# A change to a kernel

A Trainium2 kernel in raw Bass. Each change is traced through the code before it is run; then its result is given, and at the end why.

## The inputs

From the reference program:

~~~python
kernel_name = 'mk_vit_tower_cls_d2_tok_img256_r4_4430fb'
~~~

The reference program's inputs, by name, type and shape:

~~~text
x: float32 [32, 1, 224, 224]
cls_tok: float32 [1, 1, 64]
L0_tok_W: float32 [64, 49]
L0_tok_b: float32 [64]
L0_tok_pos: float32 [1, 1024, 64]
L0_attn_wq: float32 [64, 64]
L0_attn_wk: float32 [64, 64]
L0_attn_wv: float32 [64, 64]
L0_attn_wa: float32 [64, 128]
L0_attn_wg: float32 [64, 64]
L0_attn_wo: float32 [64, 64]
L0_attn_gn_weight: float32 [64]
L0_attn_gn_bias: float32 [64]
L0_attn_bias: float32 [64]
L0_ffn_attention_mask: float32 [8, 1, 1, 1024]
L0_ffn_wr: float32 [64, 1]
L0_ffn_br: float32 [1]
L0_ffn_w1: float32 [64, 256]
L0_ffn_b1: float32 [256]
L0_ffn_w2: float32 [256, 64]
L0_ffn_b2: float32 [64]
L1_attn_W_ih: float32 [64, 64]
L1_attn_W_hh: float32 [64, 64]
L1_attn_b_ih: float32 [64]
L1_attn_b_hh: float32 [64]
L1_ffn_ln1_w: float32 [64]
L1_ffn_ln2_w: float32 [64]
L1_ffn_wq: float32 [64, 64]
L1_ffn_wk: float32 [32, 64]
L1_ffn_wv: float32 [32, 64]
L1_ffn_wo: float32 [64, 64]
L1_ffn_router_w: float32 [8, 64]
L1_ffn_w1: float32 [8, 170, 64]
L1_ffn_w2: float32 [8, 64, 170]
L1_ffn_w3: float32 [8, 170, 64]
~~~

## The kernel

This version passes the check below. Parts that the changes do not touch are left out, as marked.

~~~python
import numpy as np
import concourse.bass as bass
from concourse import mybir
from contextlib import ExitStack
F32 = mybir.dt.float32
BF16 = mybir.dt.bfloat16
ALU = mybir.AluOpType
ACT = mybir.ActivationFunctionType
AX = mybir.AxisListType
B = 32
D = 64
T = 1025
CH = 257
HP = 2 * CH
TP = 2 * HP
PD = 49
KSEL = 511
NH, NKV, HD = 4, 2, 16
TB, NTB = 114, 9
SB, NSB = 128, 8
TC, NTC = 342, 3
TQ = TC * NTC
NE, HID = 8, 170
NTL = -(-NE * HID // 128)
RB = 103
# ... lines 26 to 28 left out
TERMS = [(0, 0), (0, 1), (1, 0), (1, 1), (0, 2), (2, 0)]
NT = len(TERMS)
# ... lines 31 to 35 left out
    def sb(self, ctx, name, shape, dt=F32):
        return ctx.enter_context(self.nc.sbuf_tensor(name, shape, dt))
    def ps(self, ctx, name, shape, dt=F32):
        return ctx.enter_context(self.nc.psum_tensor(name, shape, dt))
    def sem(self, name):
        self.used.append(self.sems.enter_context(self.nc.semaphore(name)))
        return self.used[-1]
# ... lines 43 to 50 left out
def wait_alone(eng, sem, value, passed):
    eng.wait_ge(sem, value)
    eng.sem_inc(passed, 1)
def mm2(nc, out, lhsT, rhs, start=True, stop=True):
    for c in range(2):
        last = nc.tensor.matmul(out[:, c, 0:CH], lhsT, rhs[:, c, :], start=start, stop=stop)
    return last
# ... lines 58 to 74 left out
def embed_phase(nc, P, A, H):
    with ExitStack() as c:
# ... lines 77 to 86 left out
        with nc.Block() as block:
            @block.sync
            def _(sp):
                with sp.Fori(0, B // 2) as j:
# ... lines 91 to 95 left out
            def _(pe):
                pe.sem_inc(patch_free, 2)
                with pe.Fori(0, B // 2) as j:
                    for k in range(2):
# ... lines 100 to 102 left out
                        last = mm2(nc, emb[k], wtok[:], patch[k])
                        last.then_inc(emb_ready, 1)
# ... lines 105 to 107 left out
            def _(dve):
                nc.vector.tensor_scalar(pos[0:64, 1:HP], pos[0:64, 1:HP], tokb[0:64, 0:1], None, ALU.add)
                nc.vector.tensor_scalar(pos[64:128, :], pos[64:128, :], tokb[64:128, 0:1], None,
                                        ALU.add).then_inc(posb_ready, 1)
# ... lines 112 to 114 left out
                with dve.Fori(0, B // 2) as j:
                    for k in range(2):
                        i = 2 * j + k
                        dve.wait_ge(emb_ready, i + 1)
                        nc.vector.tensor_tensor(H[:, i, :, :], emb[k][:, :, 0:CH], pos2,
                                                ALU.add).then_inc(emb_free, 1)
def norm_phase(nc, P, name, cst, src, dst, eps, centre, spill=None):
    with ExitStack() as c:
# ... lines 123 to 130 left out
        with nc.Block() as block:
# ... lines 132 to 137 left out
            def _(pe):
                with pe.Fori(0, B // 2) as j:
# ... lines 140 to 150 left out
            def _(act):
                act.preload_act_table_set("natural_log_exp_and_others")
                act.sem_inc(var_read, 2)
                with act.Fori(0, B // 2) as j:
# ... lines 155 to 161 left out
                    for k in range(2):
                        i = 2 * j + k
                        act.wait_ge(var_ready, i + 1)
                        nc.scalar.activation(lg[k][:], var[k][:, :, 0:CH], ACT.Ln, bias=eps).then_inc(var_read, 1)
# ... lines 166 to 171 left out
            def _(dve):
                dve.sem_inc(normed, 2)
                with dve.Fori(0, B // 2) as j:
                    for k in range(2):
# ... lines 176 to 178 left out
                        nc.vector.tensor_tensor(dst[:, i, :, :], left, rs[k][:], ALU.mult).then_inc(normed, 1)
def gate_phase(nc, P, A, H, XN):
    with ExitStack() as c:
# ... lines 182 to 189 left out
        with nc.Block() as block:
            @block.tensor
            def _(pe):
                pe.wait_ge(wo_scaled, 1)
                with pe.Fori(0, B // 2) as j:
# ... lines 195 to 203 left out
            def _(act):
                act.preload_act_table_set("silu_and_others")
                with act.Fori(0, B // 2) as j:
# ... lines 207 to 211 left out
            def _(dve):
                nc.vector.tensor_scalar(wo[:], wo[:], gnb[:, 0:1], None, ALU.mult).then_inc(wo_scaled, 1)
                dve.sem_inc(y_added, 2)
                with dve.Fori(0, B // 2) as j:
                    for k in range(2):
                        i = 2 * j + k
                        dve.wait_ge(y_ready, i + 1)
                        nc.vector.scalar_tensor_tensor(H[:, i, :, :], y[k][:, :, 0:CH], ab[:, 0:1], H[:, i, :, :],
                                                       ALU.add, ALU.add).then_inc(y_added, 1)
def token_weight_phase(nc, P, A, XN, wr_rows):
    with ExitStack() as c:
# ... lines 223 to 228 left out
        with nc.Block() as block:
            @block.tensor
            def _(pe):
                with pe.Fori(0, B // 2) as j:
# ... lines 233 to 237 left out
            def _(act):
# ... lines 239 to 241 left out
                with act.Fori(0, B // 2) as j:
# ... lines 243 to 249 left out
            def _(sp):
                with sp.Fori(0, B // 2) as j:
# ... lines 252 to 260 left out
def top_phase(nc, P, wr_rows, sel_rows):
    with ExitStack() as c:
        w = P.sb(c, "top_w", [B, TP])
# ... lines 264 to 267 left out
        with nc.Block() as block:
# ... lines 269 to 275 left out
            def _(dve):
# ... lines 277 to 279 left out
                with dve.Fori(0, (KSEL + 1) // 8) as r:
# ... lines 281 to 287 left out
                nc.vector.tensor_tensor(w[:, 0:T], left[:, 0:T], w[:, 0:T], ALU.mult).then_inc(step, 1)
                nc.vector.memset(w[:, T:TP], 0.0).then_inc(step, 1)
def mlp_phase(nc, P, A, H, XN, sel_rows):
    with ExitStack() as c:
# ... lines 292 to 302 left out
        with nc.Block() as block:
            @block.sync
            def _(sp):
                with sp.Fori(0, B // 2) as j:
# ... lines 307 to 314 left out
            def _(pe):
                with pe.Fori(0, B // 2) as j:
# ... lines 317 to 321 left out
                    for k in range(2):
# ... lines 323 to 325 left out
                        for m in range(4):
                            last = mm2(nc, y[k], w2[:, m, :], act_out[k][:, m, :, :], m == 0, m == 3)
                        last.then_inc(y_ready, 1)
            @block.scalar
            def _(act):
                act.preload_act_table_set("gelu_apprx_tanh_and_others")
                act.sem_inc(gelu_ready, 2)
                with act.Fori(0, B // 2) as j:
# ... lines 334 to 340 left out
            def _(pool):
                with pool.Fori(0, B // 2) as j:
                    for k in range(2):
                        i = 2 * j + k
                        nc.gpsimd.tensor_tensor(H[:, i, :, :], H[:, i, :, :], XN[:, i, :, :], op=ALU.add)\
                            .then_inc(r_ready, 1)
            @block.vector
            def _(dve):
                dve.sem_inc(y_read, 2)
                dve.sem_inc(t_ready, 2)
                with dve.Fori(0, B // 2) as j:
                    for k in range(2):
# ... lines 353 to 356 left out
                        nc.vector.scalar_tensor_tensor(tmp[k][:], y[k][:, :, 0:CH], b2[:, 0:1], sel[k][:],
                                                       ALU.add, ALU.mult).then_inc(y_read, 1)
                    for k in range(2):
# ... lines 360 to 362 left out
                        nc.vector.tensor_tensor(H[:, i, :, :], H[:, i, :, :], tmp[k][:], ALU.add).then_inc(t_ready, 1)
                dve.wait_ge(t_ready, B + 2)
def rnn_phase(nc, P, A, H, XN):
    with ExitStack() as c:
# ... lines 367 to 373 left out
        with nc.Block() as block:
            @block.tensor
            def _(pe):
                with pe.Fori(0, B // 2) as j:
# ... lines 378 to 386 left out
            def _(act):
                act.preload_act_table_set("exp_and_others")
                act.wait_ge(bias_ready, 1)
                with act.Fori(0, B // 2) as j:
# ... lines 391 to 398 left out
            def _(dve):
                nc.vector.tensor_tensor(bih[:], bih[:], bhh[:], ALU.add).then_inc(bias_ready, 1)
# ... lines 401 to 403 left out
                with dve.Fori(0, B // 2) as j:
                    for k in range(2):
# ... lines 406 to 408 left out
                        nc.vector.tensor_tensor(H[:, i, :, :], H[:, i, :, :], hid[k][:], ALU.add).then_inc(added, 1)
def qkv_phase(nc, P, A, HN, cst, parts_d, va_d):
    NQK = (NH + NKV) * HD
    with ExitStack() as c:
        wq = P.sb(c, "wqkv", [128, 2, 2, 128])
        ln1 = P.sb(c, "ln1", [128, 1])
        cos, sin = P.sb(c, "cos", [NQK, TP]), P.sb(c, "sin", [NQK, TP])
        qc = [P.sb(c, f"qc{k}", [NQK, TP]) for k in range(2)]
        qs = [P.sb(c, f"qs{k}", [NQK, TP]) for k in range(2)]
        r1 = [P.sb(c, f"r1_{k}", [NQK, TP]) for k in range(2)]
        part = [P.sb(c, f"part{k}", [NQK, 3, TP], BF16) for k in range(2)]
        vt = [P.sb(c, f"vt{k}", [128, TP]) for k in range(2)]
        va = [P.sb(c, f"va{k}", [128, NTB, NH, 32]) for k in range(2)]
# ... lines 422 to 433 left out
        with nc.Block() as block:
            @block.vector
            def _(dve):
                nc.vector.tensor_scalar(wq[:], wq[:], ln1[:, 0:1], None, ALU.mult).then_inc(w_scaled, 1)
                for k in range(2):
                    nc.vector.memset(va[k][:, :, :, HD:32], 1.0).then_inc(ones_set, 1)
                    nc.vector.memset(va[k][:, NTB - 1, :, 0:HD], 0.0).then_inc(ones_set, 1)
# ... lines 441 to 444 left out
                with dve.Fori(0, B // 2) as j:
                    for k in range(2):
                        i = 2 * j + k
                        for h in range(2):
                            for q in range(2):
                                s = slice(HP * h + CH * q, HP * h + CH * q + CH)
                                if q == 0:
# ... lines 452 to 454 left out
                                    last = nc.vector.tensor_tensor(
                                        qc[k][:, HP * h:HP * h + HP].rearrange("p (c n) -> p c n", c=2),
                                        plain[h][0:NQK, :, 0:CH],
                                        cos[:, HP * h:HP * h + HP].rearrange("p (c n) -> p c n", c=2), ALU.mult)
                                    last.then_inc(cos_done, 1)
                                dve.wait_ge(turned_ready, 4 * i + 2 * h + q + 1)
                                nc.vector.tensor_tensor(qs[k][:, s], turned[q][0:NQK, 0:CH], sin[:, s],
                                                        ALU.mult).then_inc(sin_done, 1)
                        dve.wait_ge(v_turned, i + 1)
                        dve.wait_ge(stored[k], 64 * j + 64)
                        vv = vtp[k][:, 0:NSB * 32].rearrange("p (b g d) -> p b g d", b=NSB, g=NKV)
                        for r in range(2):
                            nc.vector.tensor_copy(
                                va[k][:, 0:NSB, r:NH:2, 0:HD], vv)
                            last = nc.vector.tensor_copy(
                                va[k][0:4, NSB, r:NH:2, 0:HD],
                                vtp[k][0:4, NSB * 32:NTB * 32].rearrange("p (g d) -> p g d", g=NKV))
                        last.then_inc(va_done, 1)
                        dve.wait_ge(cos_done, 2 * i + 4)
                        dve.wait_ge(sin_done, 4 * i + 6)
                        nc.vector.tensor_tensor(qc[k][:], qc[k][:], qs[k][:], ALU.add).then_inc(sum_done, 1)
# ... lines 476 to 479 left out
            def _(pe):
                pe.wait_ge(w_scaled, 1)
                with pe.Fori(0, B // 2) as j:
                    for k in range(2):
# ... lines 484 to 494 left out
                        for b in range(NTB):
                            n = min(128, TP - 128 * b)
                            last = nc.tensor.transpose(vtp[k][0:n, 32 * b:32 * b + 32],
                                                       vt[k][96:128, 128 * b:128 * b + n],
                                                       cst["ident"][96:128, 96:128])
                        last.then_inc(v_turned, 1)
            @block.scalar
            def _(act):
                act.sem_inc(v_copied, 2)
                with act.Fori(0, B // 2) as j:
# ... lines 505 to 518 left out
            def _(pool):
                pool.sem_inc(d1_done, 2)
                pool.sem_inc(p3_done, 2)
                with pool.Fori(0, B // 2) as j:
                    for k in range(2):
                        i = 2 * j + k
                        pool.wait_ge(p1_done, i + 1)
                        pool.wait_ge(p3_done, i + 1)
                        nc.gpsimd.tensor_tensor(r1[k][:], qc[k][:], part[k][:, 0, :], op=ALU.subtract)\
                            .then_inc(d1_done, 1)
            @block.sync
            def _(sp):
                for k in range(2):
                    sp.sem_inc(stored[k], 64)
                with sp.Fori(0, B // 2) as j:
                    for k in range(2):
                        i = 2 * j + k
                        sp.wait_ge(va_done, i + 3)
                        sp.dma_start(va_d[bass.ds(i, 1), :, :].rearrange("a p n -> (a p) n"),
                                     va[k][:].rearrange("p b h d -> p (b h d)")).then_inc(stored[k], 16)
                        for m, done in enumerate((p1_done, p2_done, p3_done)):
                            sp.wait_ge(done, i + (3 if m == 2 else 1))
                            sp.dma_start(parts_d[bass.ds(i, 1), m, :, :].rearrange("a p n -> (a p) n"),
                                         part[k][:, m, :]).then_inc(stored[k], 16)
                for k in range(2):
                    sp.wait_ge(stored[k], 64 * (B // 2) + 64)
def load_stacks(sp, parts_d, i, Q, K, arrived):
    for n, (a, b) in enumerate(TERMS):
        sp.dma_start(Q[HD * n:HD * n + HD, :, :],
                     parts_d[bass.ds(i, 1), a, 0:NH * HD, :].rearrange("z (h d) t -> d (z h) t", d=HD))\
            .then_inc(arrived, 16)
        sp.dma_start(K[HD * n:HD * n + HD, :, :],
                     parts_d[bass.ds(i, 1), b, NH * HD:(NH + NKV) * HD, :].rearrange("z (h d) t -> d (z h) t", d=HD))\
            .then_inc(arrived, 16)
def attention_phase(nc, P, A, XN, H, parts_d, va_d, cst):
# ... lines 554 to 561 stand in the diff
        mx = P.sb(c, "mx", [TB, NTB, NH])
        m2 = P.sb(c, "mx2", [TB, 4, NH, 2])
        m3 = P.sb(c, "mx3", [TB, NH * 3])
        nm = P.sb(c, "nm", [TB, 2, NH, NTB])
        nmh = P.sb(c, "nmh", [TB, NH, NTB], BF16)
        nmT = [P.sb(c, f"nmT{k}", [NMX, TB], BF16) for k in range(2)]
        free = H[:].rearrange("p b c n -> p (b c n)")
        at = [0]
        def carve(n):
            at[0] += n
            return free[:, at[0] - n:at[0]]
        V = [carve(NTB * NH * 32).rearrange("p (b n) -> p b n", b=NTB) for _ in range(2)]
        prob = [carve(NH * TC).rearrange("p (h n) -> p h n", h=NH) for _ in range(3)]
        yv, rec, yn, lden = ([carve(TC) for _ in range(2)] for _ in range(4))
        ps = [P.ps(c, f"att_ps{n}", [128, 2, 512]) for n in range(2)]
        mp = [P.ps(c, f"att_mp{n}", [128, 512]) for n in range(2)]
        av = [P.ps(c, f"att_av{n}", [128, 512]) for n in range(2)]
        load_phase(nc, P, [(mask1f[:], A["mask1"]), (mask2f[:], A["mask2"]), (wo[:], A["attn_wo"]),
                           (sel[:], A["attn_sel"])], "att")
        set_up = P.sem("att_set_up")
# ... lines 582 to 598 stand in the diff
            n = 1 if t < 4 else 2 if t < 8 else 3
            w = TB * (t + 1) // n
            units += [(t, h, z, w * z, w) for h in range(NH) for z in range(n)]
        NU = len(units)
        pieces = [(q, s, max(SB * s, TC * q)) for q in range(NTC) for s in range(NSB + 1) if SB * s < TC * (q + 1)]
        NPC = len(pieces)
# ... lines 605 to 611 stand in the diff
                for u in (2 * p, 2 * p + 1):
                    out.append(("s", u))
                    while not last and m < NU and u >= FIRST_M + m * (NEX - 3 - FIRST_M) // NU:
                        out.append(("m", m))
                        m += 1
                    if not last and u == NEX - 3:
                        out.append(("j", 0))
                    if not last and u == NEX - 1:
                        out.append(("t", 0))
                out.append(("w", p - 1))
                for q in range(NTC):
                    if p == ends[q - 1] + 2 if q else p == 1:
                        out.append(("d", q - 1))
                    if p == ends[q - 1] + 4 if q else p == 3:
                        out.append(("o", q - 1))
            if last:
                out += [("w", NPC - 1), ("d", NTC - 1), ("o", NTC - 1)]
            return out
        MAIN, TAIL = steps(False), steps(True)
        slots = {id(x): [e for e in x if e[0] in "sto"] for x in (MAIN, TAIL)}
        assert len(slots[id(MAIN)]) % 2 == 0 and NU % 2 == 0
        def keys(s):
# ... lines 634 to 678 stand in the diff
                    last.then_inc(mscored, 1)
                def turn(slot, x):
                    pe.wait_ge(lo, x + 1)
                    nc.tensor.transpose(slot[0:NMX, 0, 0:TB], nm[:].rearrange("p a h t -> p (a h t)"),
                                        cst["ident"][0:TB, 0:TB]).then_inc(turned, 1)
                def before():
                    pe.wait_ge(stacks_in[0], S_IN)
# ... lines 686 to 692 stand in the diff
                        img = i if n >= 2 else i - 1
                        if kind == "s":
                            pe.wait_ge(expd, NEX * (img + 1) + what + 1)
                        elif kind == "o":
                            pe.wait_ge(o_added, NTC * (img + 1) + what + 1)
                        else:
# ... lines 699 to 710 stand in the diff
                        last.then_inc(scored, 1)
                    def weigh(p):
                        v = V[b] if p >= 0 else V[1 - b]
                        q, s, t0 = pieces[p]
                        x = (NTC * b + (q if p >= 0 else -1)) % 2
                        w, m = TC * (q + 1) - t0, keys(s)
                        if s == 0:
                            pe.wait_ge(rec_done, NTC * i + q + 1)
                        wait_alone(pe, expd, NEX * (i + 1) + 2 * p + 2, passed)
                        for h in range(NH):
                            last = nc.tensor.matmul(av[x][32 * h:32 * h + 32, t0 - TC * q:TC],
                                                    v[0:m, s, 32 * h:32 * h + 32],
                                                    prob[p % 3][0:m, h, 0:w], start=(s == 0), stop=(p % NPC in ends))
                        last.then_inc(summed, 1)
                    def denominators(q):
                        x = (NTC * b + q) % 2
                        pe.wait_ge(y_copied, NTC * i + q + 1)
                        nc.tensor.matmul(av[x][:, 0:TC], sel[:], yv[x], start=True, stop=True).then_inc(den_ready, 1)
                    def project(slot, q):
                        x, t0 = (NTC * b + q) % 2, TC * (q % NTC)
                        pe.wait_ge(y_normed, NTC * i + q + 3)
                        for hf in range(2):
                            a, e = max(t0, HP * hf), min(t0 + TC, HP * hf + HP)
                            if a < e:
# ... lines 735 to 741 stand in the diff
                        if first and kind in "wdo" and what < 0:
                            n += kind == "o"
                            continue
                        if kind in "sto":
                            slot_free(n)
                            slot = ps[n % 2]
                            n += 1
                        if kind == "s":
# ... lines 750 to 757 stand in the diff
                            weigh(what)
                        elif kind == "d":
                            denominators(what)
                        elif kind == "o":
                            project(slot, what)
                image.eng = pe
                every_image(image, before)
# ... lines 765 to 787 stand in the diff
                every_image(image, lambda: act.sem_inc(expd, NEX))
            @block.vector
            def _(dve):
                def reduce(n, x):
                    t, h, z, s, w = units[n]
                    dve.wait_ge(mscored, NU * x + n + 1)
                    if t < 4:
                        out = mx[:, t, h:h + 1]
                    elif t < 8:
                        out = m2[:, t - 4, h, z:z + 1]
                    else:
                        out = m3[:, 3 * h + z:3 * h + z + 1]
                    nc.vector.tensor_reduce(out, mp[n % 2][0:TB, 0:w], axis=AX.X, op=ALU.max).then_inc(reduced, 1)
                def join(x):
                    dve.wait_ge(reduced, NU * x + NU)
                    nc.vector.tensor_reduce(mx[:, 4:8, :], m2[:], axis=AX.X, op=ALU.max).then_inc(joined, 1)
                    nc.vector.tensor_reduce(mx[:, 8, :], m3[:].rearrange("p (h c) -> p h c", c=3),
                                            axis=AX.X, op=ALU.max).then_inc(joined, 1)
                    dve.wait_ge(joined, 2 * x + 2)
                    mT = mx[:].rearrange("p t h -> p h t")
                    nc.vector.tensor_scalar(nmh[:], mT, -1.0, None, ALU.mult).then_inc(hi, 1)
                    dve.wait_ge(hi, 2 * x + 1)
                    nc.vector.tensor_copy(nm[:, 0, :, :], nmh[:]).then_inc(hi, 1)
                    nc.vector.scalar_tensor_tensor(nm[:, 1, :, :], mT, -1.0, nmh[:], ALU.mult, ALU.subtract)\
                        .then_inc(lo, 1)
                def copy_turned(slot, x, b):
                    dve.wait_ge(turned, x + 1)
                    nc.vector.tensor_copy(nmT[b][:], slot[0:NMX, 0, 0:TB]).then_inc(nm_copied, 1)
                def before():
                    dve.sem_inc(summed, 3)
                    dve.sem_inc(rec_done, 2)
                    dve.sem_inc(y_normed, 2)
                    dve.sem_inc(o_added, NTC)
                    for n in range(NU):
# ... lines 822 to 828 stand in the diff
                        n += kind in "sto"
                        if first and kind in "wdo" and what < 0:
                            continue
                        if kind == "m":
                            reduce(what, i + 1)
                        elif kind == "j":
                            join(i + 1)
                        elif kind == "t":
                            copy_turned(slot, i + 1, 1 - b)
                        elif kind == "w" and what % NPC in ends:
                            q = pieces[what][0] if what >= 0 else -1
                            x = (NTC * b + q) % 2
                            dve.wait_ge(summed, NPC * i + what + 1 + 3)
                            dve.wait_ge(y_normed, NTC * i + q + 1)
                            nc.vector.tensor_copy(yv[x], av[x][:, 0:TC]).then_inc(y_copied, 1)
# ... lines 844 to 850 stand in the diff
                            flatx = XN[:, img, :, :].rearrange("p c n -> p (c n)")
                            for hf in range(2):
                                a, e = max(t0, HP * hf), min(t0 + TC, HP * hf + HP)
                                if a < e:
                                    r, cs = slice(64 * hf, 64 * hf + 64), slice(a - HP * hf, e - HP * hf)
                                    last = nc.vector.tensor_tensor(flatx[r, cs], flatx[r, cs],
                                                                   slot[r, 0, a - t0:e - t0], ALU.add)
                            last.then_inc(o_added, 1)
                image.eng = dve
                every_image(image, before)
                dve.wait_ge(o_added, NTC * B + NTC)
def router_phase(nc, P, A, FL, cst, we_d):
    E2 = 2 * NE
    NB_ = 5
    with ExitStack() as c:
        rw, ln2 = P.sb(c, "rw", [128, E2]), P.sb(c, "ln2r", [128, 1])
        lg = [P.sb(c, f"lg{k}", [E2, NB_ * RB]) for k in range(2)]
        LT = P.sb(c, "LT", [RB, B, NB_ * E2])
        load_phase(nc, P, [(rw[:], A["rw"]), (ln2[:], A["ln2"])], "router")
        w_scaled, lg_ready, lg_copied, turned, lt_copied = (P.sem(f"rt_{x}") for x in
                                                            ("w_scaled", "lg_ready", "lg_copied", "turned", "lt_copied"))
        passed = P.sem("rt_passed")
        with ExitStack() as cc:
            lp = [P.ps(cc, f"rt_lp{k}", [E2, 2, 512]) for k in range(2)]
            tp = [P.ps(cc, f"rt_tp{k}", [RB, 512]) for k in range(2)]
            with nc.Block() as block:
                @block.vector
                def _(dve):
                    nc.vector.tensor_scalar(rw[:], rw[:], ln2[:, 0:1], None, ALU.mult).then_inc(w_scaled, 1)
# ... lines 880 to 882 left out
                    with dve.Fori(0, B // 2) as j:
# ... lines 884 to 890 left out
                def _(pe):
                    pe.wait_ge(w_scaled, 1)
                    with pe.Fori(0, B // 2) as j:
# ... lines 894 to 897 left out
                        for k in range(2):
# ... lines 899 to 901 left out
                            for b in range(NB_):
                                last = nc.tensor.transpose(tp[k][:, E2 * b:E2 * b + E2], lg[k][:, RB * b:RB * b + RB],
                                                           cst["ident"][0:E2, 0:E2])
                            last.then_inc(turned, 1)
                @block.scalar
                def _(act):
                    with act.Fori(0, B // 2) as j:
# ... lines 909 to 913 left out
        with ExitStack() as cc:
# ... lines 915 to 925 left out
            with nc.Block() as block:
# ... lines 927 to 932 left out
                def _(dve):
# ... lines 934 to 943 left out
                    then(v.tensor_reduce(den[:], pr, axis=AX.X, op=ALU.add))
                    then(v.reciprocal(den[:], den[:]))
                    then(v.tensor_tensor(pr, pr, wide(den), ALU.mult))
                    for r in range(2):
                        then(v.tensor_reduce(top[r][:], pr, axis=AX.X, op=ALU.max))
                        then(v.tensor_tensor(work[:], pr, wide(top[r]), ALU.is_equal))
                        then(v.tensor_tensor(work[:], work[:], rk, ALU.mult))
                        then(v.tensor_reduce(m[:], work[:], axis=AX.X, op=ALU.max))
                        then(v.tensor_tensor(hot[r][:], work[:], wide(m), ALU.is_equal))
                        if r == 0:
                            then(v.scalar_tensor_tensor(pr, hot[0][:], -2.0, pr, ALU.mult, ALU.add))
                    then(v.tensor_tensor(den[:], top[0][:], top[1][:], ALU.add))
                    then(v.tensor_scalar(den[:], den[:], 1e-9, None, ALU.add))
                    then(v.reciprocal(den[:], den[:]))
                    for r in range(2):
                        then(v.tensor_tensor(top[r][:], top[r][:], den[:], ALU.mult))
                        then(v.tensor_tensor(hot[r][:], hot[r][:], wide(top[r]), ALU.mult))
                    then(v.tensor_tensor(pr, hot[0][:], hot[1][:], ALU.add))
        with ExitStack() as cc:
# ... lines 963 to 970 left out
            with nc.Block() as block:
                @block.scalar
                def _(act):
                    with act.Fori(0, B // 2) as j:
# ... lines 975 to 979 left out
                def _(pe):
                    with pe.Fori(0, B // 2) as j:
# ... lines 982 to 986 left out
                def _(dve):
                    dve.sem_inc(copied, 2)
                    with dve.Fori(0, B // 2) as j:
# ... lines 990 to 1003 left out
def expert_phase(nc, P, A, XN, FL, h4_d, we_d, out_d):
    with ExitStack() as c:
# ... lines 1006 to 1009 left out
        with ExitStack() as cc:
            raw = [P.sb(cc, f"ex_raw{n}", [128, NTL * 128]) for n in range(2)]
            rest = P.sb(cc, "ex_rest", [128, NTL * 128])
            third = P.sb(cc, "ex_third", [128, NTL * 128], BF16)
# ... lines 1014 to 1017 left out
            with nc.Block() as block:
                @block.vector
                def _(dve):
                    nc.vector.tensor_copy(spread[:], spread32[:]).then_inc(spread_cast, 1)
                    for n in range(2):
                        nc.vector.tensor_scalar(raw[n][:], raw[n][:], ln2[:, 0:1], None, ALU.mult).then_inc(w_scaled, 1)
                    dve.wait_ge(w_scaled, 2)
                    n = 0
                    for w, r in zip(ws, raw):
                        n = cut(nc, w_cut, dve, r[:], w[:, 0, :], rest[:], w[:, 1, :], third[:], n)
                        nc.vector.tensor_copy(w[0:64, 2, :], third[0:64, :])
# ... lines 1029 to 1033 left out
        xs = [P.sb(c, f"ex_xs{n}", [128, 2, TP], BF16) for n in range(2)]
        we = [P.sb(c, f"ex_we{n}", [3 * NE, TP], BF16) for n in range(2)]
# ... lines 1036 to 1050 left out
        with nc.Block() as block:
            @block.gpsimd
            def _(pool):
                for k in range(2):
                    pool.sem_inc(xs_ready[k], NLD)
                with pool.Fori(0, B // 2) as j:
                    for k in range(2):
# ... lines 1058 to 1070 left out
                        nc.gpsimd.tensor_tensor(h4c, XN[:, i, :, :], h4c, op=ALU.add).then_inc(r_ready, 1)
            @block.sync
            def _(sp):
                with sp.Fori(0, B // 2) as j:
# ... lines 1075 to 1089 left out
            def _(pe):
                pe.sem_inc(image_read, 2)
                with pe.Fori(0, B // 2) as j:
                    for k in range(2):
                        i = 2 * j + k
                        pe.wait_ge(xs_ready[k], NLD * j + 2 * NLD)
                        def three(out, w, t, h):
                            for q in range(2):
                                s = HP * h + CH * q
                                for m in range(3):
                                    last = nc.tensor.matmul(out[:, q, 0:CH], w[:, m, 128 * t:128 * t + 128],
                                                            xs[k][:, m // 2, s:s + CH], start=m == 0, stop=m == 2)
                            return last
                        def second(t, q):
# ... lines 1104 to 1107 left out
                            for h in range(2):
                                last = nc.tensor.matmul(y[64 * h:64 * h + 64, q, 0:CH], w2[:, t, :],
                                                        hu[2 * (t % 2) + h][:, q, :], start=t == 0, stop=t == NTL - 1)
                            if q == 1:
                                last.then_inc(down, 1)
                        for t in range(NTL):
                            for h in range(2):
# ... lines 1115 to 1120 left out
                                for q in range(2):
                                    last = nc.tensor.matmul(wp[:, q, 0:CH], spread[:, 128 * t:128 * t + 128],
                                                            we[k][:, HP * h + CH * q:HP * h + CH * q + CH],
                                                            start=True, stop=True)
                                last.then_inc(w_ready, 1)
# ... lines 1126 to 1132 left out
            def _(act):
# ... lines 1134 to 1137 left out
                with act.Fori(0, B // 2) as j:
# ... lines 1139 to 1149 left out
            def _(dve):
# ... lines 1151 to 1153 left out
                dve.sem_inc(down, 2)
                with dve.Fori(0, B // 2) as j:
                    for k in range(2):
                        i = 2 * j + k
                        for u in range(NU):
                            n = NU * i + u
                            t, h = u // 2, u % 2
                            buf = hu[2 * (t % 2) + h]
                            dve.wait_ge(silu_done, n + 2)
                            dve.wait_ge(u_ready, n + 1)
                            if h == 0:
                                dve.wait_ge(down, NTL * i + t + 1)
                            nc.vector.tensor_tensor(buf[:], sl[u % 2][:], up[:, :, 0:CH], ALU.mult).then_inc(gated, 1)
                            dve.wait_ge(gated, n + 3)
                            dve.wait_ge(w_ready, n + 1)
                            nc.vector.tensor_tensor(buf[:], buf[:], wp[:, :, 0:CH], ALU.mult).then_inc(weighted, 1)
                        dve.wait_ge(down, NTL * i + NTL + 2)
                        dve.wait_ge(r_ready, i + 1)
                        h4c = h4[k][:].rearrange("p (c n) -> p c n", c=2)
                        nc.vector.tensor_tensor(h4c, h4c, y[:, :, 0:CH], ALU.add).then_inc(y_read, 1)
def build(nc, A, out_d):
    with ExitStack() as ctx:
        P = Place(nc)
        H = P.sb(ctx, "H", [128, B, 2, CH])
        XN = P.sb(ctx, "XN", [128, B, 2, CH])
        ident, centre, average = (P.sb(ctx, n, [128, 128]) for n in ("ident", "centre", "average"))
        ident16 = P.sb(ctx, "ident16", [128, 128], BF16)
        cst = {"ident": ident, "centre": centre[:], "average": average[:], "ident16": ident16[:]}
        def dram(name, shape, dt=F32):
            return nc.dram_tensor(name, shape, dt, kind="Internal").ap()
        wr_rows, sel_rows = dram("wr_rows", [B, 2, HP]), dram("sel_rows", [B, 2, HP])
        h4_d = dram("h4_d", [128, B * HP])
        parts_d = dram("parts_d", [B, 3, (NH + NKV) * HD, TP], BF16)
        va_d = dram("va_d", [B, 128, NTB * NH * 32])
        we_d = dram("we_d", [3, 2 * NE, B, 5 * RB], BF16)
        load_phase(nc, P, [(ident[:], A["ident"]), (centre[:], A["centre"]), (average[:], A["average"])], "common")
        ident_cast = P.sem("ident_cast")
        with nc.Block() as block:
            @block.vector
            def _(dve):
                nc.vector.tensor_copy(ident16[:], ident[:]).then_inc(ident_cast, 1)
        embed_phase(nc, P, A, H)
        P.clear()
        norm_phase(nc, P, "n1", cst, H, XN, 1e-5, True)
        P.clear()
        gate_phase(nc, P, A, H, XN)
        P.clear()
        norm_phase(nc, P, "n2", cst, H, XN, 1e-5, True)
        P.clear()
        token_weight_phase(nc, P, A, XN, wr_rows)
        P.clear()
        top_phase(nc, P, wr_rows, sel_rows)
        P.clear()
        mlp_phase(nc, P, A, H, XN, sel_rows)
        P.clear()
        norm_phase(nc, P, "n3", cst, H, XN, 1e-5, True)
        P.clear()
        rnn_phase(nc, P, A, H, XN)
        P.clear()
        norm_phase(nc, P, "n4", cst, H, XN, 1e-5, True, spill=h4_d)
        P.clear()
        norm_phase(nc, P, "n5", cst, XN, H, 1e-6, False)
        P.clear()
        qkv_phase(nc, P, A, H, cst, parts_d, va_d)
        P.clear()
        attention_phase(nc, P, A, XN, H, parts_d, va_d, cst)
# ... lines 1220 to 1231 left out
def layouts(x):
# ... lines 1233 to 1238 left out
    z = np.zeros((PD, B, TP), np.float32)
# ... lines 1240 to 1242 left out
    z = np.zeros((D, TP), np.float32)
# ... lines 1244 to 1259 left out
    turn = np.concatenate([np.roll(np.arange(HD), -HD // 2) + HD * h for h in range(8)])
# ... lines 1261 to 1266 left out
    z = np.zeros((NH, 32, D), np.float32)
    z[:, 0:HD] = wo.reshape(NH, HD, D)
# ... lines 1269 to 1278 left out
def tables():
# ... lines 1280 to 1283 left out
    inv = 1.0 / 10000.0 ** (np.arange(0, HD, 2, dtype=np.float32) / HD)
    ang = np.outer(np.arange(TP, dtype=np.float32), inv)
    ang = np.concatenate([ang, ang], -1).T
    sign = np.where(np.arange(HD) < HD // 2, -1.0, 1.0).astype(np.float32)[:, None]
    r["cos"] = np.tile(np.cos(ang), (NH + NKV, 1)).astype(np.float32)
    r["sin"] = np.tile(np.sin(ang) * sign, (NH + NKV, 1)).astype(np.float32)
    a = np.arange(128)
    r["mask1"] = np.where(a[None, :TB] > a[:TB, None], NEG, 0.0).astype(np.float32)
    r["mask2"] = np.where(a[:, None] > a[None, :], NEG, 0.0).astype(np.float32)
    z = np.zeros((128, 128), np.float32)
    for h in range(NH):
        z[32 * h + HD, 32 * h:32 * h + 32] = 1.0
# ... lines 1296 to 1302 left out
def kernel(**inputs):
# ... lines 1304 to 1312 left out
    o = r.results[0]["out_0"].reshape(2, D, B, HP).transpose(2, 0, 3, 1).reshape(B, TP, D)
    return np.ascontiguousarray(o[:, :T])
~~~

## The check

Each version is built for the chip and then run in the instruction-level simulator with its race detector on. The run must end, and the outputs must be finite and agree with the reference within bounds. A version can fail by a data race, a semaphore race, a deadlock, NaN or inf, wrong values, a read of memory that it has not written, or a refusal by the build. The simulator fills memory that was never written with NaN and refuses most reads of bytes that still belong to an earlier tile.

## Change 1, to the kernel above

~~~diff
--- before.py
+++ after.py
@@ -554,8 +554,8 @@
     NR = HD * NT + 2
     NMX = 2 * NH * NTB
     with ExitStack() as c:
-        Q = [P.sb(c, f"aq{k}", [NR, NH, TP], BF16) for k in range(2)]
-        K = [P.sb(c, f"ak{k}", [NR, NKV, TP], BF16) for k in range(2)]
+        Q = [P.sb(c, f"aq{k}", [NR, NH, TP], BF16) for k in range(3)]
+        K = [P.sb(c, f"ak{k}", [NR, NKV, TP], BF16) for k in range(3)]
         mask1, mask2 = P.sb(c, "mask1", [TB, TB], BF16), P.sb(c, "mask2", [128, 128], BF16)
         mask1f, mask2f = P.sb(c, "mask1f", [TB, TB]), P.sb(c, "mask2f", [128, 128])
         wo, sel = P.sb(c, "attn_wo", [128, D]), P.sb(c, "attn_sel", [128, 128])
@@ -582,17 +582,17 @@
         with nc.Block() as block:
             @block.vector
             def _(dve):
-                for k in range(2):
+                for k in range(3):
                     nc.vector.memset(K[k][HD * NT:NR, :, :], 1.0).then_inc(set_up, 1)
                 nc.vector.tensor_copy(mask1[:], mask1f[:]).then_inc(set_up, 1)
                 nc.vector.tensor_copy(mask2[:], mask2f[:]).then_inc(set_up, 1)
-        stacks_in = [P.sem(f"att_stacks_in{k}") for k in range(2)]
+        stacks_in = [P.sem(f"att_stacks_in{k}") for k in range(3)]
         rest_in = [P.sem(f"att_rest_in{k}") for k in range(2)]
         scored, expd, summed = P.sem("att_scored"), P.sem("att_exp"), P.sem("att_summed")
         mscored, reduced, joined = P.sem("att_mscored"), P.sem("att_reduced"), P.sem("att_joined")
         hi, lo, turned, nm_copied = (P.sem(f"att_{x}") for x in ("hi", "lo", "turned", "nm_copied"))
         y_copied, den_ready, rec_done, y_normed = (P.sem(f"att_{x}") for x in ("y_copied", "den_ready", "rec_done", "y_normed"))
-        rec_ready = P.sem("att_rec_ready")
+        ln_done, rec_ready, newton = (P.sem(f"att_{x}") for x in ("ln_done", "rec_ready", "newton"))
         o_ready, o_added, passed = P.sem("att_o_ready"), P.sem("att_o_added"), P.sem("att_passed")
         units = []
         for t in range(NTB):
@@ -605,7 +605,7 @@
         NEX = 2 * NPC
         ends = [max(p for p in range(NPC) if pieces[p][0] == q) for q in range(NTC)]
         S_IN, R_IN = 16 * 2 * NT, 16 * (2 * NH + 1)
-        FIRST_M = 6
+        FIRST_M = 1
         def steps(last):
             out, m = [], 0
             for p in range(NPC):
@@ -634,45 +634,50 @@
             return SB if s < NSB else 1
         def every_image(run, before):
             before()
-            run(0, 0, 0, MAIN, True)
-            with run.eng.Fori(0, B // 2 - 1) as j:
-                run(2 * j + 1, 1, j, MAIN, False)
-                run(2 * j + 2, 0, j + 1, MAIN, False)
-            run(B - 1, 1, B // 2 - 1, TAIL, False)
+            run(0, 0, 0, 0, 0, MAIN, True)
+            with run.eng.Fori(0, (B - 2) // 6) as j:
+                for z in range(1, 7):
+                    run(6 * j + z, z % 2, 3 * j + z // 2, z % 3, 2 * j + z // 3, MAIN, False)
+            run(B - 1, (B - 1) % 2, (B - 1) // 2, (B - 1) % 3, (B - 1) // 3, TAIL, False)
         with nc.Block() as block:
             @block.sync
             def _(sp):
-                def load(x, b):
-                    load_stacks(sp, parts_d, x, Q[b], K[b], stacks_in[b])
+                def load(x, g):
+                    load_stacks(sp, parts_d, x, Q[g], K[g], stacks_in[g])
+                def rows(x, b, g):
                     sp.dma_start(V[b].rearrange("p b n -> p (b n)"),
                                  va_d[bass.ds(x, 1), :, :].rearrange("a p n -> (a p) n")).then_inc(rest_in[b], 16)
-                def rows(x, b):
                     sp.wait_ge(nm_copied, x + 1)
                     for a in range(2):
                         for h in range(NH):
                             r = NTB * (NH * a + h)
-                            sp.dma_start(Q[b][HD * NT + a:HD * NT + a + 1, h, 0:TB * NTB].rearrange("p (t n) -> p t n", n=TB),
+                            sp.dma_start(Q[g][HD * NT + a:HD * NT + a + 1, h, 0:TB * NTB].rearrange("p (t n) -> p t n", n=TB),
                                          nmT[b][r:r + NTB, :]).then_inc(rest_in[b], 16)
                 load(0, 0)
-                rows(0, 0)
                 load(1, 1)
-                rows(1, 1)
-                with sp.Fori(0, B // 2 - 1) as j:
-                    for b in range(2):
-                        x = 2 * j + 2 + b
-                        sp.wait_ge(summed, NPC * (x - 1) + 3)
-                        load(x, b)
-                        rows(x, b)
+                rows(0, 0, 0)
+                load(2, 2)
+                rows(1, 1, 1)
+                def next_image(x, z, more):
+                    sp.wait_ge(summed, NPC * (x - 1) + 3)
+                    if more:
+                        load(x + 1, z % 3)
+                    rows(x, z % 2, (z + 2) % 3)
+                with sp.Fori(0, (B - 2) // 6 - 1) as j:
+                    for z in range(6):
+                        next_image(6 * j + z + 2, z, True)
+                for z in range(6):
+                    next_image(B - 6 + z, z, z < 5)
             @block.tensor
             def _(pe):
-                def top_unit(n, x, b, wait):
+                def top_unit(n, x, g, wait):
                     t, h, z, s, w = units[n]
                     slot = mp[n % 2]
                     if wait:
                         pe.wait_ge(reduced, NU * x + n - 1)
                     edge = s + w == TB * (t + 1)
-                    last = nc.tensor.matmul(slot[0:TB, 0:w], Q[b][0:HD * NT, h, TB * t:TB * t + TB],
-                                            K[b][0:HD * NT, h // 2, s:s + w], start=True, stop=not edge)
+                    last = nc.tensor.matmul(slot[0:TB, 0:w], Q[g][0:HD * NT, h, TB * t:TB * t + TB],
+                                            K[g][0:HD * NT, h // 2, s:s + w], start=True, stop=not edge)
                     if edge:
                         last = nc.tensor.matmul(slot[0:TB, w - TB:w], cst["ident16"][0:TB, 0:TB],
                                                 mask1[:], start=False, stop=True)
@@ -686,7 +691,7 @@
                     for n in range(NU):
                         top_unit(n, 0, 0, n >= 2)
                     turn(ps[1], 0)
-                def image(i, b, half, order, first):
+                def image(i, b, half, g, third, order, first):
                     mine = slots[id(order)]
                     def slot_free(n):
                         kind, what = mine[n - 2] if n >= 2 else slots[id(MAIN)][n - 2]
@@ -699,12 +704,12 @@
                             pe.wait_ge(nm_copied, img + 2)
                     def score(slot, u):
                         q, s, t0 = pieces[u // 2]
-                        g, w, m = u % 2, TC * (q + 1) - t0, keys(s)
+                        kv, w, m = u % 2, TC * (q + 1) - t0, keys(s)
                         for z in range(2):
                             a, e = t0 - SB * s, min(SB, TC * (q + 1) - SB * s)
                             edge = a < SB and s < NSB
-                            last = nc.tensor.matmul(slot[0:m, z, 0:w], K[b][:, g, SB * s:SB * s + m],
-                                                    Q[b][:, 2 * g + z, t0:t0 + w], start=True, stop=not edge)
+                            last = nc.tensor.matmul(slot[0:m, z, 0:w], K[g][:, kv, SB * s:SB * s + m],
+                                                    Q[g][:, 2 * kv + z, t0:t0 + w], start=True, stop=not edge)
                             if edge:
                                 last = nc.tensor.matmul(slot[0:m, z, 0:e - a], cst["ident16"], mask2[:, a:e],
                                                         start=False, stop=True)
@@ -735,7 +740,7 @@
                                 last = nc.tensor.matmul(slot[64 * hf:64 * hf + 64, 0, a - t0:e - t0],
                                                         wo[:], yn[x][:, a - t0:e - t0], start=True, stop=True)
                         last.then_inc(o_ready, 1)
-                    pe.wait_ge(stacks_in[b], S_IN * half + S_IN)
+                    pe.wait_ge(stacks_in[g], S_IN * third + S_IN)
                     pe.wait_ge(rest_in[b], R_IN * half + R_IN)
                     n = 0
                     for kind, what in order:
@@ -750,8 +755,8 @@
                             score(slot, what)
                         elif kind == "m":
                             if what == 0:
-                                pe.wait_ge(stacks_in[1 - b], S_IN * (half + b) + S_IN)
-                            top_unit(what, i + 1, 1 - b, True)
+                                pe.wait_ge(stacks_in[(g + 1) % 3], S_IN * (third + (g == 2)) + S_IN)
+                            top_unit(what, i + 1, (g + 1) % 3, True)
                         elif kind == "t":
                             turn(slot, i + 1)
                         elif kind == "w":
@@ -765,23 +770,23 @@
             @block.scalar
             def _(act):
                 act.preload_act_table_set("natural_log_exp_and_others")
-                def image(i, b, half, order, first):
+                def image(i, b, half, g, third, order, first):
                     n = 0
                     for kind, u in order:
                         if kind == "d" and not (first and u < 0):
                             x = (NTC * b + u) % 2
                             act.wait_ge(den_ready, NTC * i + u + 1)
-                            nc.scalar.activation(lden[x], av[x][:, 0:TC], ACT.Ln).then_inc(rec_done, 1)
-                            act.wait_ge(rec_done, NTC * i + u + 3)
+                            nc.scalar.activation(lden[x], av[x][:, 0:TC], ACT.Ln).then_inc(ln_done, 1)
+                            act.wait_ge(ln_done, NTC * i + u + 1)
                             act.wait_ge(y_normed, NTC * i + u + 1)
                             nc.scalar.activation(rec[x], lden[x], ACT.Exp, scale=-1.0).then_inc(rec_ready, 1)
                         if kind == "s":
                             q, s, t0 = pieces[u // 2]
-                            g, w, m = u % 2, TC * (q + 1) - t0, keys(s)
+                            kv, w, m = u % 2, TC * (q + 1) - t0, keys(s)
                             act.wait_ge(scored, NEX * i + u + 1)
-                            if g == 0:
+                            if kv == 0:
                                 act.wait_ge(summed, NPC * i + u // 2 + 1)
-                            nc.scalar.activation(prob[(u // 2) % 3][0:m, 2 * g:2 * g + 2, 0:w],
+                            nc.scalar.activation(prob[(u // 2) % 3][0:m, 2 * kv:2 * kv + 2, 0:w],
                                                  ps[n % 2][0:m, :, 0:w], ACT.Exp, scale=0.25).then_inc(expd, 1)
                         n += kind in "sto"
                 image.eng = act
@@ -822,7 +827,7 @@
                         reduce(n, 0)
                     join(0)
                     copy_turned(ps[1], 0, 0)
-                def image(i, b, half, order, first):
+                def image(i, b, half, g, third, order, first):
                     n = 0
                     for kind, what in order:
                         slot = ps[n % 2]
@@ -844,7 +849,13 @@
                         elif kind == "d":
                             x = (NTC * b + what) % 2
                             dve.wait_ge(rec_ready, NTC * i + what + 1)
-                            nc.vector.tensor_tensor(yn[x], yv[x], rec[x], ALU.mult).then_inc(y_normed, 1)
+                            nc.vector.tensor_tensor(lden[x], rec[x], av[x][:, 0:TC], ALU.mult).then_inc(rec_done, 1)
+                            dve.wait_ge(rec_done, NTC * i + what + 3)
+                            nc.vector.scalar_tensor_tensor(rec[x], lden[x], -2.0, rec[x], ALU.add, ALU.mult)\
+                                .then_inc(newton, 1)
+                            dve.wait_ge(newton, NTC * i + what + 1)
+                            nc.vector.scalar_tensor_tensor(yn[x], rec[x], -1.0, yv[x], ALU.mult, ALU.mult)\
+                                .then_inc(y_normed, 1)
                         elif kind == "o":
                             dve.wait_ge(o_ready, NTC * i + what + 1)
                             img, t0 = (i if what >= 0 else i - 1), TC * (what % NTC)
~~~

### Trace

1. Hunks in order.
- a: `Q`, `K` go from 2 to 3 buffers (SBUF).
- b: the memset of `K` rows 96:98 covers 3 buffers, so `set_up` totals 5; `stacks_in` has 3 semaphores; `ln_done` and `newton` are new.
- c: `FIRST_M` goes from 6 to 1 and moves the "m" steps.
- d: `every_image` unrolls by 6 and passes `g`, `third`; on SP the `V` load moves into `rows`, stacks load one image further ahead; `top_unit` indexes by `g`.
- e, f: the `image` signature; `score` reads `Q[g]`, `K[g]`.
- g, h: the PE waits on `stacks_in`.
- i: on ACT, Ln increments `ln_done` in place of `rec_done`.
- j, k: on DVE, a Newton step reads `av[x]` (PSUM), writes `lden`, `rec`, `yn`, increments `rec_done`, `newton`, `y_normed`.

2. Space. NR = 98. `Q` takes 4·1028·2 = 8224 bytes per partition and `K` 4112, so the growth is 12336. `H` and `XN` take 2·65792 = 131584, the constants 1792, three stacks 37008, masks 228+256+456+512 = 1452, `wo` and `sel` 768, `mx` to `nmT` about 1150. The sum is about 173750 bytes, near 170 KiB. The Trainium skill, page "SBUF — State Buffer", gives about 208 KiB usable. What `Place` allocates itself is not printed.

3. `set_up`. No printed line waits on it, so no count goes stale; the set-up block ends before the main block. PE's read of `K[2]` rows 96:98 comes after PE's waits on `reduced`, which DVE increments on instructions that it issues after the memset, so it is ordered after the memset; the code of the block boundary is not printed.

4. Indices in `every_image`. For i = 6j+z: b = i%2, half = i//2, g = i%3, third = i//3. At j=0, z=3: i=3, half 1, g 0, third 1. At j=4, z=6: i=30, half 15, third 10. The tail: i=31, g=1, third=10. The wait for "m" 0 concerns image i+1: buffer (g+1)%3, count third + (g==2) = (i+1)//3. For i=2: `stacks_in[0]` ≥ 192·2, the loads of images 0 and 3. Correct.

5. SP loop. `Fori(0, 4)` gives x = 2..25, the tail x = 26..31 with z = x−26. Load buffer z%3 against (x+1)%3: x=2, z=0 gives 0; x=26 gives 27%3 = 0; x=30, z=4 gives 31%3 = 1. Rows buffer (z+2)%3 = x%3: x=31, z=5 gives 1. Every image is loaded once; `rest_in` gets 9 DMAs per image, R_IN = 144.

6. Overwrite of `Q[g]`, `K[g]`, `V[b]`. `load(x+1)` replaces image x−2. NPC = 3+6+9 = 18, NEX = 36. `sp.wait_ge(summed, NPC * (x - 1) + 3)` with the preset of 3 means all weighs of images 0..x−2 are complete. The last weigh follows `wait_alone(pe, expd, ...)`, each Exp follows `scored`, so all scores of x−2 are done. `V[b]` held image x−2, covered by the same wait. `rows(x)` writes rows 96:98 of `Q[x%3]`, last read by image x−3. `stacks_in[g]` cannot be filled by a later load before PE's wait, since `load(x+1)` needs weighs of image x−2, which PE issues after both its waits on that buffer. `rest_in[b]` closes likewise.

7. Deadlock through `FIRST_M = 1`? During image i, PE needs stacks i+1 after step ("s",1). That load is issued in `next_image(i)`, after `summed` for image i−2, which is weigh −1 in image i−1 at p=0. It comes before `rows(i)`, which PE needs anyway. NU = 16+32+12 = 60; the last threshold is 1 + 59·32//60 = 32 ≤ 33, so all units come before "j". `rows(x)` waits `nm_copied` ≥ x+1, produced at the end of image x−1 with no need of later SP work. No cycle. `nmT[b]` rewritten for x+2 occurs in image x+1, after PE's `rest_in` wait for image x.

8. Order of steps. ends = [2, 8, 17]. For q=0: "d" −1 at p=1, "o" −1 at p=3; q=1: "d" 0 at p=4, "o" 0 at p=6; q=2: "d" 1 at p=10. The tail appends "w" 17, "d" 2, "o" 2, after "d" 1 at p=10. Number each chunk c = 3i+q; x = c%2.

9. `rec_done` now comes from DVE. PE: `pe.wait_ge(rec_done, NTC * i + q + 1)` = c+1, with preset 2 that is c−1 increments, chunks 0..c−2. The DVE read of `av[x]` for chunk c−2 follows `rec_ready`, which follows Ln by `ln_done`. So both PSUM readers of chunk c−2 finish before the weigh with s=0 rewrites the bank. Cycle check: chunk c=3i+1 starts at piece 3, weighed at p=4, and needs "d" −1 from p=1. Chunk 3i+2 starts at piece 9, weighed at p=10, needs "d" 0 from p=4. Chunk 3i, weighed at p=1, needs "d" 1 of the previous image. All earlier. ACT and DVE on one bank: Ln, then DVE after `rec_ready`; serialized.

10. DVE self-waits. `rec_done` ≥ c+3 is 2 plus c+1 increments, its own product. `newton` ≥ c+1 is its own. One incrementer each, apart from the preset on the same queue. The product has one PSUM input, which the Trainium skill, page "PSUM — Partial Sum Buffer", allows. Arithmetic: l = r·d, r ← (l−2)·r, yn = −r·yv = r(2−rd)·yv. Sign correct. `sel` broadcasts the denominator row to all 32 rows of each head, so d is positive on all 128 partitions.

11. `lden[x]` has a new writer and reader on DVE. DVE's write follows Exp's read by `rec_ready`. Does ACT's next Ln, for chunk c+2, follow DVE's read of `lden[x]` for chunk c? Ln is issued after `act.wait_ge(den_ready, ...)` only; the `y_normed` wait stands after it. Follow `den_ready` c+2: `denominators` waits `y_copied` ≥ c+3, the copy `yv[x] ← av[x]` for chunk c+2. That copy is preceded by `dve.wait_ge(y_normed, NTC * i + q + 1)`, which for chunk c+2 is c+3: preset 2 plus c+1 increments, chunks 0..c. The `y_normed` instruction for chunk c came after `dve.wait_ge(newton, c+1)`, and `newton` is attached to the instruction that reads `lden`. The chain is closed: read of `lden` → `newton` → `y_normed` → `y_copied` → `den_ready` → Ln.

12. `rec[x]`. ACT's Exp for chunk c+2 waits `y_normed` ≥ c+3, covering chunk c's write and read of `rec` on DVE. The in-place write of `rec` follows the first read by the `rec_done` wait. `yn[x]` against `project` of chunk c−2: that matmul precedes on PE the `denominators` of chunk c (for example "o" −1 at p=3, chunk 1's "d" at p=10); the Trainium skill, page "TensorE: Matmul & The Clock Gate", states that matmuls complete in program order, and `den_ready` leads to `rec_ready`.

13. Removed wait: ACT's `rec_done` wait is replaced by `ln_done` ≥ c+1, with no preset, its own Ln. The count is right. `mp` slots: `reduced` ≥ 60x+n−1 guards unit n−2 regardless of position. For early "m", `reduce` of image i+1 writes `mx`, read by `join(i)`; PE's `turn` waited `lo`, and the units follow it, so `mscored` closes this.

14. Weighing. No count disagrees, no cycle appears, and space fits. The riskiest new access is Ln rewriting `lden[x]` after DVE's read, closed by `dve.wait_ge(y_normed, NTC * i + q + 1)` ahead of the `yv` copy. The remaining risk lies in unprinted builder limits for the larger loop bodies. The version is expected to pass.

Verdict before the run: it passes the check (chance of passing: 82 in 100).

### Result

The version passed the check.

## Why change 1 passed

A near version produced NaN or inf:

~~~text
NonfiniteError: parts_d has 65792 nan elements, 100%
~~~

From that version to this one:

~~~diff
--- before.py
+++ after.py
@@ -659,10 +659,14 @@
                 load(2, 2)
                 rows(1, 1, 1)
-                with sp.Fori(0, (B - 2) // 6) as j:
+                def next_image(x, z, more):
+                    sp.wait_ge(summed, NPC * (x - 1) + 3)
+                    if more:
+                        load(x + 1, z % 3)
+                    rows(x, z % 2, (z + 2) % 3)
+                with sp.Fori(0, (B - 2) // 6 - 1) as j:
                     for z in range(6):
-                        x = 6 * j + z + 2
-                        sp.wait_ge(summed, NPC * (x - 1) + 3)
-                        load(x + 1, z % 3)
-                        rows(x, z % 2, (z + 2) % 3)
+                        next_image(6 * j + z + 2, z, True)
+                for z in range(6):
+                    next_image(B - 6 + z, z, z < 5)
             @block.tensor
             def _(pe):
@@ -1191,5 +1195,5 @@
         wr_rows, sel_rows = dram("wr_rows", [B, 2, HP]), dram("sel_rows", [B, 2, HP])
         h4_d = dram("h4_d", [128, B * HP])
-        parts_d = dram("parts_d", [B + 1, 3, (NH + NKV) * HD, TP], BF16)
+        parts_d = dram("parts_d", [B, 3, (NH + NKV) * HD, TP], BF16)
         va_d = dram("va_d", [B, 128, NTB * NH * 32])
         we_d = dram("we_d", [3, 2 * NE, B, 5 * RB], BF16)
~~~

The stacks are now loaded one image ahead, so the easiest place to break is the last trip on SP. `qkv_phase` writes `parts_d` only for images 0 to 31. The tail `next_image(B - 6 + z, z, z < 5)` with `if more:` skips the load at x = 31, so the last load is image 31, issued at x = 30.

The near version ran `Fori(0, (B - 2) // 6)`, five trips, up to x = 31, and called `load(x + 1, z % 3)` unguarded. That reads image 32, which exists only because `parts_d` was declared with `B + 1` images, and nothing writes it. The count fits: a `Q` transfer in `load_stacks` moves 16 × 4 × 1028 = 65792 elements. The message names no instruction; it is likely the first `Q` DMA of that load.

The rule comes from the check and the message: unwritten memory holds NaN, and the run stops on it here, although no printed matmul reads `Q[2]` after image 29. What a chip does with that load is not run. Before the change the loop loaded image x itself, at most 31.

Buffer reuse is closed by `sp.wait_ge(summed, NPC * (x - 1) + 3)`, and Ln's rewrite of `lden[x]` by `dve.wait_ge(y_normed, NTC * i + q + 1)`.

The trace in hindsight. Step 5 decided it: it ran x = 2..25 and 26..31, took the last load at x = 30 as image 31, and found every image loaded once. It did not quote the guard `z < 5`, and step 14 ranked the `lden[x]` rewrite as riskiest, whereas the near version failed on the last load.

Two steps rested on left-out lines: step 2 on what `Place` allocates, and step 10 on the table `z` being stored as `attn_sel`. The result settles the space and the builder limits of step 14, and settles step 10 for the simulator only.

To carry over. When a loop's loads are moved further ahead, run the last trip by hand and check that the highest index loaded is one that an earlier phase writes. Enlarging the scratch tensor keeps the read in bounds but leaves it on unwritten memory.
